# A change to a kernel

A Trainium2 kernel in Tile. Each change is traced through the code before it is run; then its result is given, and at the end why.

## The inputs

From the reference program:

~~~python
kernel_name = 'mk_flamingo_gated_d2_seqx_r4_202b23'
~~~

The reference program's inputs, by name, type and shape:

~~~text
x: float32 [16, 256, 256]
ctx_1024: float32 [16, 77, 256]
fside_BxSxS2_0: float32 [16, 256, 77]
mask_BxSxS2_ik1: int32 [16, 256, 77]
g_xattn: float32 [2]
g_ffn: float32 [2]
L0_xattn_ln1_g: float32 [256]
L0_xattn_ln1_b: float32 [256]
L0_xattn_ln2_g: float32 [256]
L0_xattn_ln2_b: float32 [256]
L0_xattn_Wq: float32 [256, 1024]
L0_xattn_Wkv: float32 [256, 2048]
L0_xattn_Wo: float32 [1024, 256]
L0_ffn_router_w: float32 [8, 256]
L0_ffn_expert_weights: float32 [8, 256, 256]
L1_xattn_wq_k: float32 [256, 256]
L1_xattn_wq_b: float32 [256]
L1_xattn_wk_k: float32 [256, 256]
L1_xattn_wk_b: float32 [256]
L1_xattn_wv_k: float32 [256, 256]
L1_xattn_wv_b: float32 [256]
L1_xattn_wo_k: float32 [256, 256]
L1_xattn_wo_b: float32 [256]
L1_ffn_Wq: float32 [256, 512]
L1_ffn_Wk: float32 [256, 512]
L1_ffn_Wv: float32 [256, 512]
L1_ffn_Wqa: float32 [256, 64]
L1_ffn_Wqb: float32 [64, 512]
L1_ffn_Wka: float32 [256, 64]
L1_ffn_Wkb: float32 [64, 512]
L1_ffn_Wg1a: float32 [256, 16]
L1_ffn_Wg1b: float32 [16, 512]
L1_ffn_bg1: float32 [512]
L1_ffn_Wg2a: float32 [256, 16]
L1_ffn_Wg2b: float32 [16, 512]
L1_ffn_bg2: float32 [512]
L1_ffn_We: float32 [256, 4]
L1_ffn_Wga: float32 [256, 64]
L1_ffn_Wgb: float32 [64, 512]
L1_ffn_norm_w: float32 [64]
L1_ffn_Wo: float32 [512, 256]
~~~

## The kernel

This version passes the check below. Parts that the changes do not touch are left out, as marked.

~~~python
from contextlib import ExitStack
import numpy as np
import concourse.bass as bass
import concourse.tile as tile
from concourse import mybir
from concourse._compat import with_exitstack
from concourse.masks import make_identity
F32 = mybir.dt.float32
I32 = mybir.dt.int32
AF = mybir.ActivationFunctionType
ALU = mybir.AluOpType
AX = mybir.AxisListType
PSUM = bass.MemoryType.PSUM
P = 128
B, S, D = 16, 256, 256
# ... lines 16 to 33 left out
def flamingo_kernel(tc: tile.TileContext, t, out):
    nc = tc.nc
    with tc.tile_pool(name="flag", bufs=1) as fp:
        check = {n: fp.tile(shape, F32, tag=n, name=n) for n, shape in (
            ("esum", [P, 2 * S]), ("rsum", [P, S]), ("most", [P, 2 * B]), ("uneven", [P, B]),
            ("gates", [P, 2 * B]), ("second", [P, 16]), ("logs", [P, 2 * B]),
            ("rows", [P, 2, 8]), ("rsum2", [P, 2 * B]), ("rsum0", [P, 4 * B]))}
        for x in check.values():
# ... lines 42 to 48 left out
def layers(ctx: ExitStack, tc: tile.TileContext, t, out, check):
    nc = tc.nc
    fast = check is not None
    cp = ctx.enter_context(tc.tile_pool(name="const", bufs=1))
    st = ctx.enter_context(tc.tile_pool(name="stats", bufs=4))
# ... lines 54 to 63 left out
    def load_w(name, rows, cols, pool=cp):
        w = pool.tile([P, rows // P, cols], F32, tag=name, name=name)
        src = t[name].rearrange("(k p) f -> p k f", p=P)
        step = min(rows // P, max(1, (1 << 20) // (P * cols * 4)))
        for k in range(0, rows // P, step):
# ... lines 69 to 73 left out
    ws1 = s1.enter_context(tc.tile_pool(name="s1w", bufs=1, side="right"))
    if fast:
        ctxs = s0.enter_context(tc.tile_pool(name="f0c", bufs=2))
# ... lines 77 to 84 left out
    def load_c(b):
        if b in c_new:
            j, n = c_new[b], c_count(c_new[b])
            cs[b] = ctxs.tile([P, D], F32, tag="c", name="c")
            nc.sync.dma_start(out=cs[b][:n], in_=t["ctx"].rearrange("b s d -> (b s) d")[P * j:P * j + n])
# ... lines 90 to 92 left out
    if fast:
        load_c(0)
    wkv0 = load_w("wkv0", D, 2048, w0)
    if fast:
        load_x(1)
        load_c(1)
# ... lines 99 to 104 left out
    rw1 = load_w("rw1", D, 32, ws1)
    ew1 = load_w("ew1", D, 2048, ws1)
# ... lines 107 to 109 left out
    if fast:
        bv, own, pmask = (w12.tile(shape, F32, tag=n, name=n) for n, shape in (
            ("bv", [P, D]), ("own", [P, 2, 32]), ("pmask", [P, 2])))
        before, offs = (ws1.tile(shape, F32, tag=n, name=n) for n, shape in (
# ... lines 114 to 127 left out
    ones = const("ones", [P, P])
    nc.gpsimd.memset(ones, 1.0)
# ... lines 130 to 172 left out
    def turned_squares(xT, x, portion):
        for n in portion:
# ... lines 175 to 177 left out
    def softmax_last(pool, tag, src, shape):
# ... lines 179 to 184 left out
        den = st.tile([P, a], F32, tag=tag + "den", name=tag + "den")
        dve3.tensor_reduce(den, e, AX.X, ALU.add)
        dve3.reciprocal(den, den)
        pool3.tensor_tensor(e, e, bc(den, shape, 2), ALU.mult)
# ... lines 189 to 201 left out
    def stage0():
        with ExitStack() as sx:
            w1 = sx.enter_context(tc.tile_pool(name="s0w1", bufs=1, reuse_waits="tile"))
            w2 = sx.enter_context(tc.tile_pool(name="s0w2", bufs=2, reuse_waits="tile"))
            w3 = sx.enter_context(tc.tile_pool(name="s0w3", bufs=3, reuse_waits="tile"))
            psc = sx.enter_context(tc.tile_pool(name="s0psc", bufs=2, space=PSUM, reuse_waits="tile"))
            pss = sx.enter_context(tc.tile_pool(name="s0ps", bufs=4, space=PSUM, reuse_waits="tile"))
            def bank(name):
                return pss.tile([P, 512], F32, tag="ps", name=name)
            xn, cn, kvT, v, o = {}, {}, {}, {}, {}
            def norms(b):
                y = w1.tile([P, 2, D], F32, tag="y", name="y")
# ... lines 214 to 242 left out
            def scores(b, m, i):
# ... lines 244 to 264 left out
                den = st.tile([P, 2], F32, tag="den", name="den")
                for j in range(2):
                    nc.scalar.activation(p[:, j, :], sc[:, j, :NK], AF.Exp, bias=nmax[:, j:j + 1],
                                         accum_out=den[:, j:j + 1])
                return b, m, i, p, den
            def values(b, m, i, p, den):
                rden = st.tile([P, 2], F32, tag="rden", name="rden")
                nc.vector.reciprocal(rden, den)
# ... lines 273 to 291 left out
            def project(b):
                for i in range(2):
                    oT = w2.tile([P, 8, P], F32, tag="oT", name="oT")
                    for h in range(2):
                        ps = bank("oT")
                        for m in range(4):
                            nc.tensor.transpose(ps[:, m * P:(m + 1) * P],
                                                o[b][:, i, (4 * h + m) * P:(4 * h + m + 1) * P], ident)
                        nc.scalar.copy(oT[:, 4 * h:4 * h + 4, :], ps.rearrange("p (m q) -> p m q", m=4))
                    ps = bank("proj")
                    for m in range(8):
                        nc.tensor.matmul(ps[:, :D], oT[:, m, :], wo0[:, m, :], start=m == 0, stop=m == 7)
                    nc.vector.scalar_tensor_tensor(xs[b][:, i, :], ps[:, :D], gate[:, 0:1], xs[b][:, i, :],
                                                   ALU.mult, ALU.add)
            norms(0)
            keys_values(0)
            behind, ended = None, None
            for b in range(B):
                for m in range(8):
# ... lines 311 to 314 left out
                    for i in range(2):
                        now = scores(b, m, i)
                        if behind is not None:
                            values(*behind)
                        behind = now
                        if ended is not None and i == 1:
                            project(ended)
                            ended = None
                ended = b
            values(*behind)
            project(B - 1)
    class Route:
        def __init__(self):
            self.pos = w12.tile([P, B, 2, 2, 2], I32, tag="pos", name="pos")
            self.rows = [tc.dram_tile([8 * ALL_ROWS, D], F32, name=f"rows{n}") for n in range(2)]
# ... lines 330 to 333 left out
        def stats(self, b):
            self.mv[b] = moments(xs[b])
        def norm(self, b):
            self.xn[b] = ws1.tile([P, 2, D], F32, tag=f"rxn{b % 2}", name="rxn")
            normed(self.xn[b], xs[b], *self.mv.pop(b))
        def turn(self, b, bank, portion=None):
            if portion:
                if b not in self.xnT:
                    self.xnT[b] = ws1.tile([P, 2, S], F32, tag="rxnT", name="rxnT")
                turned_squares(self.xnT[b], self.xn[b], range(*portion))
                return
            xnT, xn = ws1.tile([P, 2, S], F32, tag="rxnT", name="rxnT"), self.xn[b]
            self.xnT[b] = xnT
            ps = bank("rtr")
            for k in range(2):
                for i in range(2):
                    pe.transpose(ps[:, (2 * k + i) * P:(2 * k + i + 1) * P], xn[:, i, k * P:(k + 1) * P], ident)
            act.copy(xnT, ps.rearrange("p (k s) -> p k s", k=2))
        def logits(self, b, bank):
            ps, xnT = bank("rt"), self.xnT.pop(b)
            for k in range(2):
                for q in range(4):
                    pe.matmul(ps[32 * q:32 * q + 32, :64], rw1[:, k, :],
                              xnT[:, k, :].rearrange("p (i q t) -> p i q t", i=2, q=4)[:, :, q, :],
                              start=k == 0, stop=k == 1)
            self.turned(b, ps)
        def turned(self, b, ps):
            self.ps[b] = ws1.tile([P, 2, 32], F32, tag="turned", name="turned")
            dve.transpose(self.ps[b].rearrange("p n e -> p (n e)"), ps[:, :64])
        def exps(self, b):
            z = self.ps.pop(b)[:, :, :8]
            mx = st.tile([P, 2], F32, tag="rmx", name="rmx")
            dve.tensor_reduce(mx, z, AX.X, ALU.max)
            e = self.e[b] = st.tile([P, 2, 8], F32, tag="re", name="re")
            dve.tensor_tensor(e, z, bc(mx, [P, 2, 8], 2), ALU.subtract)
            act.activation(e, e, AF.Exp)
        def choose(self, b):
            shape, e = [P, 2, 8], self.e[b]
            h1, h2, q, p2 = (st.tile(shape, F32, tag=n, name=n) for n in ("h1", "h2", "rq", "p2"))
            c, m2, den = (st.tile([P, 2], F32, tag=n, name=n) for n in ("rc", "m2", "rden"))
            first = bc(prio, shape, 1)
            dve.scalar_tensor_tensor(q, e, 1.0, first, ALU.is_equal, ALU.mult)
            dve.tensor_reduce(den, e, AX.X, ALU.add)
# ... lines 377 to 384 left out
            self.hs[b], self.m2[b] = (h1, h2), (m2, den)
        def weigh(self, b):
            (h1, h2), (m2, den) = self.hs[b], self.m2.pop(b)
# ... lines 388 to 391 left out
            dve.tensor_scalar(r[:, 1], den, 1e-6, 1.0, ALU.mult, ALU.add)
            dve.tensor_tensor(hs[:, 0], h1, h2, ALU.add)
            dve.tensor_tensor(r[:, 1], r[:, 1], m2, ALU.add)
            dve.tensor_copy(r[:, 0], den)
# ... lines 396 to 404 left out
        def weighted(self, b):
            if b < 0:
                return []
            w, add, xn = self.e.pop(b), self.add.pop(b), self.xn.pop(b)
            xw = self.xw[b] = ws1.tile([P, 2, 2, D], F32, tag=f"xw{b % 2}", name="xw")
            def rows(i):
                for k in range(2):
                    act.activation(xw[:, i, k, :], xn[:, i, :], AF.Identity, scale=w[:, k, i:i + 1])
            def rest():
                for i in range(2):
                    act.activation(xs[b][:, i, :], xs[b][:, i, :], AF.Identity, bias=add[:, i:i + 1])
            return [lambda: rows(0), lambda: rows(1), rest]
        def ranks(self, b, bank):
            hs, h1, h2 = self.hs[b]
            ps = bank("rank")
            for q in range(4):
                pe.matmul(ps[32 * q:32 * q + 32, :64], hs.rearrange("p w i e -> p (w i e)"),
                          before[:, q:5:4 - q, :], start=True, stop=True)
            self.turned(b, ps)
        def place(self, b):
            (_, h1, h2), ps, count = self.hs.pop(b), self.ps.pop(b), check["rows"][:, b // 8]
            base = st.tile([P, 2, 2, 8], F32, tag="base", name="base")
            at = st.tile([P, 2, 2, 2, 8], F32, tag="at", name="at")
            row = st.tile([P, 2, 2, 2], F32, tag="row", name="row")
            n = st.tile([P, 2, 8], F32, tag="nth", name="nth")
            dve.tensor_tensor(n, ps[:, 0, :16].rearrange("p (i e) -> p i e", i=2), bc(count, [P, 2, 8], 1), ALU.add)
            dve.tensor_tensor(count, count, ps[:, 1, 24:32], ALU.add)
# ... lines 432 to 434 left out
            for k, h in enumerate((h1, h2)):
# ... lines 436 to 438 left out
        def scatter(self, b, n):
            i, k = n // 2, n % 2
            pool.indirect_dma_start(
                out=self.rows[b // 8], out_offset=bass.IndirectOffsetOnAxis(ap=self.pos[:, b, 0, i, k:k + 1], axis=0),
                in_=self.xw[b][:, i, k, :], in_offset=None)
# ... lines 444 to 450 left out
    if fast:
        route = Route()
    def by_expert(rows, e):
        n = ALL_ROWS if rows in route.rows else ROWS
        return rows[e * n:e * n + ROWS].rearrange("(p n) d -> p n d", p=P)
    def clear_rows():
        zero = ws1.tile([P, P], F32, tag="zero", name="zero")
        nc.gpsimd.memset(zero, 0.0)
        n = ROWS // P
        for rows in route.rows:
            for e in range(8):
                nc.sync.dma_start(out=by_expert(rows, e).rearrange("p n (x d) -> p (n x) d", d=P),
                                  in_=bc(zero, [P, 2 * n, P], 1))
    def stage0_fast():
# ... lines 465 to 470 stand in the diff
            def bank(name):
                return pair(name)[:, 0, :]
            esum, rsum = check["esum"], check["rsum0"]
            xn, cn, kvT, v, oT, ctxT = {}, {}, {}, {}, {}, {}
            vctx = [tc.dram_tile([S2, 1024], F32, name=f"vctx{b}") for b in range(B)]
            chunks = [slice(0, P), slice(P, S), slice(S, NK)]
            counts = [P, P, S2]
            y, mvs, tallies = {}, {}, []
            def norm_c(b):
                if b in c_new:
                    n = c_count(c_new[b])
                    mvs[b, "c"] = moments(cs[b][:n].unsqueeze(1), n, 1)
            def norm_x(b):
                mvs[b, "x"] = moments(xs[b])
            def norm_y(b):
                mvs[b, "y"] = moments(y[b])
            def normed_y(b):
                y[b] = w1.tile([P, 2, D], F32, tag="y", name="y")
                normed(y[b], xs[b], *mvs.pop((b, "x")))
            def normed_all(b):
                xn[b] = w1.tile([P, 2, D], F32, tag="xn", name="xn")
                normed(xn[b], y.pop(b), *mvs.pop((b, "y")))
                if b in c_new:
                    n = c_count(c_new[b])
                    cn[b] = w1.tile([P, 1, D], F32, tag="cn", name="cn")
                    normed(cn[b][:n], cs[b][:n].unsqueeze(1), *mvs.pop((b, "c")), n, 1)
            def turn(b):
# ... lines 498 to 500 left out
                n = 0 if j is None else c_count(j)
# ... lines 502 to 527 left out
                dve.tensor_copy(to[:n, 512:], both[:n, 1, :])
            def all_values(b, turns=lambda *a: None, between=()):
                v[b] = w2.tile([P, 3, 1024], F32, tag="v", name="v")
                between = list(between)
                if b in c_new:
                    j = c_new[b]
# ... lines 534 to 540 stand in the diff
                    for to in range(1, B):
                        for jj, at, row, n in c_pieces(to):
                            if jj == j:
                                nc.sync.dma_start(out=vctx[to][row:row + n], in_=vc[at:at + n, :])
                if b > 0:
                    nc.sync.dma_start(out=v[b][:S2, 2, :], in_=vctx[b])
                for c in range(2):
                    both = some_values(kvT[b][:, :, chunks[c]], P)
                    if c == 0:
                        turns(4 if b in c_new else 0, 8)
                    copied(v[b][:, c, :], both, P)
                    turns(8 + 4 * c, 12 + 4 * c)
# ... lines 553 to 557 left out
            def heads(b, g, n):
                if n == 0:
                    qk[b, g] = w2.tile([P, 2, S + NK], F32, tag="qk", name="qk")
                m = 2 * g + n
                both = pair("qk")
                psq, psk = both[:, 0, :], both[:, 1, :]
                for k in range(2):
                    pe.matmul(psq[:, :S], wq0[:, k, m * P:(m + 1) * P], kvT[b][:, k, :S], start=k == 0, stop=k == 1)
                for k in range(2):
                    pe.matmul(psk[:, :NK], wkv0[:, k, m * P:(m + 1) * P], kvT[b][:, k, :], start=k == 0, stop=k == 1)
                act.mul(qk[b, g][:, n, :S], psq[:, :S], 0.125)
                dve.tensor_copy(qk[b, g][:, n, S:], psk[:, :NK])
            def scores(b, g):
                x_qk = qk.pop((b, g))
                e = w2.tile([P, 6, 2, S], F32, tag="e", name="e")
                for slot in ((0, 1), (2, 5), (3, 4)):
                    sc = pair("sc").rearrange("p j (x s) -> p j x s", x=2)
                    rows = counts[slot[0] % 3]
                    for x, u in enumerate(slot):
                        n, c = divmod(u, 3)
                        for j in range(2):
                            r = slice(64 * j, 64 * j + 64)
                            pe.matmul(sc[:rows, j, x, :], x_qk[r, n, S + chunks[c].start:S + chunks[c].stop],
                                             x_qk[r, n, :S], start=True, stop=True)
                    act.activation(e[:rows, slot[0]:slot[1] + 1:slot[1] - slot[0]],
# ... lines 583 to 607 stand in the diff
                            n, j = divmod(h, 2)
                            lo = (4 * g + h) * 64 + 32 * i
# ... lines 610 to 615 stand in the diff
                                  bc(rd, [P, 2, S], 1), ALU.mult)
                tallies.append((rd, rsum[:, 4 * b + g:4 * b + g + 1]))
            def tally():
                for rd, to in tallies:
                    act.activation(rd, rd, AF.Identity, accum_out=to)
                tallies.clear()
            def project(b):
                both = pair("proj")
                for i in range(2):
                    for m in range(8):
# ... lines 626 to 638 stand in the diff
                        f(b + d, *a)
            def warm(src, n):
                ps = bank("warm")
                for _ in range(n):
                    pe.matmul(ps[:, :D], ones, src, start=True, stop=True)
            mvs[0, "x"] = moments(xs[0], by_act=True)
            norm_c(0)
            warm(xs[0][:, 0, :], 3)
            normed_y(0)
            mvs[0, "y"] = moments(y[0], by_act=True)
            warm(y[0][:, 1, :], 3)
            normed_all(0)
            turn(0)
# ... lines 652 to 712 stand in the diff
        pss = s_banks.enter_context(tc.tile_pool(name="f012ps", bufs=4, space=PSUM, reuse_waits="tile"))
        def shared_bank(name):
            return pss.tile([P, 512], F32, tag="ps", name=name)
    else:
        stage0()
    s0.close()
    w3 = ctx.enter_context(tc.tile_pool(name="s3w", bufs=1, reuse_waits="tile"))
# ... lines 720 to 743 left out
        ps = bank("tr")
# ... lines 745 to 749 left out
    def stage1():
        with ExitStack() as sx:
            w2 = sx.enter_context(tc.tile_pool(name="s1w2", bufs=2, reuse_waits="tile"))
            w3_ = sx.enter_context(tc.tile_pool(name="s1w3", bufs=3, reuse_waits="tile"))
            pss = sx.enter_context(tc.tile_pool(name="s1ps", bufs=8, space=PSUM, reuse_waits="tile"))
            def bank(name):
                return pss.tile([P, 512], F32, tag="ps", name=name)
            def route(b):
# ... lines 758 to 760 left out
                ps = bank("rt")
# ... lines 762 to 799 left out
            ahead = route(0)
            for b in range(B):
                now = ahead
                if b + 1 < B:
                    ahead = route(b + 1)
                experts(b, *now)
    def stage2():
        with ExitStack() as sx:
            w2 = sx.enter_context(tc.tile_pool(name="s2w2", bufs=2, reuse_waits="tile"))
            w3_ = sx.enter_context(tc.tile_pool(name="s2w3", bufs=3, reuse_waits="tile"))
            psc = sx.enter_context(tc.tile_pool(name="s2psc", bufs=2, space=PSUM, reuse_waits="tile"))
            pss = sx.enter_context(tc.tile_pool(name="s2ps", bufs=4, space=PSUM, reuse_waits="tile"))
            def bank(name):
                return pss.tile([P, 512], F32, tag="ps", name=name)
            def prepare(b):
# ... lines 815 to 848 left out
                nc.tensor.matmul(ps[:S2, :D], ones[0:1, :S2], brow[:, 0, :], start=False, stop=True)
                nc.scalar.copy(v, ps[:S2, :D])
                return gp, neg, qT, kd, v
            def scores(b, i, gp, neg, qT, kd, v):
# ... lines 853 to 867 left out
                den = st.tile([P, 16], F32, tag="den", name="den")
                nc.vector.tensor_reduce(den, p, AX.X, ALU.add)
                nc.vector.reciprocal(den, den)
                pg = w3_.tile([P, 16, S2], F32, tag="pg", name="pg")
                nc.gpsimd.tensor_tensor(pg, p, bc(gp[:, i, :], [P, 16, S2], 1), ALU.mult)
                return b, i, pg, den, v
            def values(b, i, pg, den, v):
# ... lines 875 to 889 left out
                nc.vector.tensor_tensor(o.rearrange("p (h d) -> p h d", h=16),
                                        ps[:, :D].rearrange("p (h d) -> p h d", h=16),
                                        bc(den, [P, 16, 16], 2), ALU.mult)
# ... lines 893 to 900 left out
                nc.tensor.matmul(ps[:, :D], ones[0:1, :], brow[:, 1, :], start=False, stop=True)
                nc.vector.scalar_tensor_tensor(xs[b][:, i, :], ps[:, :D], gate[:, 2:3], xs[b][:, i, :],
                                               ALU.mult, ALU.add)
            behind, ahead = None, prepare(0)
            for b in range(B):
                now = ahead
                for i in range(2):
                    unit = scores(b, i, *now)
                    if i == 0 and b + 1 < B:
                        ahead = prepare(b + 1)
                    if behind is not None:
                        values(*behind)
                    behind = unit
            values(*behind)
    ctx_side = {}
    def stage1_fast(keep, prep, bank):
        with ExitStack() as sx:
            w1 = sx.enter_context(tc.tile_pool(name="f1w1", bufs=1, reuse_waits="tile"))
            w2 = sx.enter_context(tc.tile_pool(name="f1w2", bufs=2, reuse_waits="tile"))
            w3_ = sx.enter_context(tc.tile_pool(name="f1w3", bufs=3, reuse_waits="tile"))
            w4 = sx.enter_context(tc.tile_pool(name="f1w4", bufs=4, reuse_waits="tile"))
            psx = sx.enter_context(tc.tile_pool(name="f1ps", bufs=4, space=PSUM, reuse_waits="tile"))
            def own_bank(name):
                return psx.tile([P, 512], F32, tag="ps", name=name)
            dve.tensor_scalar(gbo, gbo, gate[:, 2:3], None, ALU.mult)
            kb = w1.tile([P, 2, 2], F32, tag="kb", name="kb")
            dve.tensor_tensor(kb, bc(vec[:, V_KB:V_KB + 2], [P, 2, 2], 2), bc(pmask, [P, 2, 2], 1), ALU.mult)
            mks, cTs = {}, {}
            def load(b):
                mks[b] = w3_.tile([S2, S], I32, tag="mk", name="mk")
                nc.sync.dma_start(out=mks[b], in_=t["maskT"][b])
                if b % 4 == 0:
                    cTs[b // 4] = w1.tile([P, 2, 4, S2], F32, tag=f"cT{b // 4}", name=f"cT{b // 4}")
# ... lines 934 to 956 left out
            def context(b):
# ... lines 958 to 962 left out
                vc = keep.tile([S2, D], F32, tag=f"vc{b}", name=f"vc{b}")
                dve.tensor_tensor(vc, ps[:S2, :D], bv[:S2], ALU.add)
                ctx_side[b] = negs[b], kds[b // 4][:, :, :, b % 4 * S2:(b % 4 + 1) * S2], vc
# ... lines 966 to 968 left out
            def place_of(u):
                x, j = divmod(u, per)
                return x, x // 8, x % 8, 2 * j, min(2 * j + 2, tiles)
            def fetch(x):
                xin[x] = w3_.tile([P, tiles, D], F32, tag="xin", name="xin")
                nc.sync.dma_start(out=xin[x], in_=by_expert(route.rows[x // 8], x % 8))
            def turned(u):
                x, _, e, lo, hi = place_of(u)
                ps = own_bank("xT")
                for i in range(lo, hi):
                    for k in range(2):
                        pe.transpose(ps[:, (2 * (i - lo) + k) * P:(2 * (i - lo) + k + 1) * P],
                                     xin[x][:, i, k * P:(k + 1) * P], ident)
                n = 2 * (hi - lo)
                xT[u] = w2.tile([P, 4, P], F32, tag="xT", name="xT")
                act.copy(xT[u][:, :n], ps[:, :n * P].rearrange("p (x s) -> p x s", s=P))
            def expert(u):
# ... lines 986 to 994 left out
                if lo == 0 or hi == tiles:
                    lo = min(lo, 2)
                    nc.sync.dma_start(out=by_expert(route.out[half], e)[:, lo:hi], in_=ys[x][:, lo:hi])
            last = B - 1
            half = 8 * per
            def weighted():
                for x in route.weighted(last):
                    x()
            weighted = []
            def weigh_rows(n):
                if n == 0:
                    weighted.extend(route.weighted(last))
                weighted[n]()
            steps = {0: [(route.ranks, last - 1, bank)], 1: [(route.place, last - 1), (route.stats, last)],
                     3: [(route.norm, last)], 5: [(route.turn, last, bank)], 6: [(route.logits, last, bank)],
                     7: [(route.exps, last)], 8: [(route.choose, last)], 9: [(route.weigh, last)],
                     10: [(route.ranks, last, bank), (weigh_rows, 0)], 11: [(weigh_rows, 1), (route.place, last)],
                     12: [(weigh_rows, 2)],
                     half + 6: [(prep.stats, 0)], half + 10: [(prep.norm, 0)], half + 11: [(prep.stats, 1)],
                     half + 13: [(prep.turn, 0)], half + 15: [(prep.norm, 1)], half + 16: [(prep.stats, 2)],
                     half + 17: [(prep.queries, 0)], half + 19: [(prep.turn, 1)], half + 20: [(prep.spread, 0)]}
            for n in range(4):
                steps.setdefault(2 + n, []).append((route.scatter, last - 1, n))
                steps.setdefault(13 + n, []).append((route.scatter, last, n))
# ... lines 1019 to 1021 left out
            def units(lo, hi):
                turned(lo)
                for u in range(lo, hi):
# ... lines 1025 to 1027 left out
                    if u + 1 < hi:
                        turned(u + 1)
                    expert(u)
                    if half <= u < half + 22:
                        route.next_gather()
# ... lines 1033 to 1036 left out
            units(0, half)
            for b in range(B):
# ... lines 1039 to 1041 left out
                if b >= 6:
                    route.next_gather()
            units(half, 2 * half)
    class Prepare:
# ... lines 1046 to 1052 left out
        def stats(self, b):
            self.mv[b] = moments(xs[b], by_act=b < 3)
        def norm(self, b):
# ... lines 1056 to 1062 left out
        def turn(self, b):
            x, ps = self.xn.pop(b), self.bank("tr")
            xnT = self.xnT[b] = self.pool.tile([P, 2, S], F32, tag="xnT", name="xnT")
            for k in range(2):
                for i in range(2):
                    pe.transpose(ps[:, (2 * k + i) * P:(2 * k + i + 1) * P], x[:, i, k * P:(k + 1) * P], ident)
            act.copy(xnT, ps.rearrange("p (k s) -> p k s", k=2))
# ... lines 1070 to 1078 left out
    def stage2_fast(prep, bank, begin):
        with ExitStack() as sx:
            w1 = sx.enter_context(tc.tile_pool(name="f2w1", bufs=1, reuse_waits="tile"))
            w2e = sx.enter_context(tc.tile_pool(name="f2w2e", bufs=2, reuse_waits="tile"))
            w2 = sx.enter_context(tc.tile_pool(name="f2w2", bufs=2, reuse_waits="tile"))
            w2p = sx.enter_context(tc.tile_pool(name="f2w2p", bufs=2, reuse_waits="tile"))
            w3_ = sx.enter_context(tc.tile_pool(name="f2w3", bufs=3, reuse_waits="tile"))
            psc = sx.enter_context(tc.tile_pool(name="f2psc", bufs=1, space=PSUM, side="right", reuse_waits="tile"))
            most, rsum = check["most"], check["rsum2"]
            es, pgs, oT, gps, gpx, ods = {}, {}, {}, {}, {}, {}
# ... lines 1089 to 1091 left out
            def scores(b, c):
                neg, kd, _ = ctx_side[b]
                qT = prep.qT[b]
                sc = psc.tile([P, 4, 2, S], F32, tag="sc", name="sc")
                for h in range(2):
                    for g in range(4):
                        r = slice(32 * g, 32 * g + 32)
                        pe.matmul(sc[:S2, g, h, :], kd[r, c, h, :], qT[r, c, :], start=True, stop=True)
                e = es[b, c] = w2e.tile([S2, 4, 2, S], F32, tag="e", name="e")
                act.activation(e, sc[:S2], AF.Exp, bias=neg, accum_out=most[:S2, 2 * b + c:2 * b + c + 1])
                if c == 0:
                    gpx[b] = bank("gpx")
                    act.copy(gpx[b][:S2, :S], gps.pop(b))
            def weigh(b, c, lo, hi):
                gp, e = gpx[b][:S2, :S], es[b, c]
# ... lines 1107 to 1109 left out
            def values(b, c):
# ... lines 1111 to 1114 left out
                for lo, x in ((0, pgs.pop((b, c))), (S, es.pop((b, c)))):
# ... lines 1116 to 1130 left out
            def project(b):
                ps, x = bank("proj"), oT.pop(b)
                for c in range(2):
                    for i in range(2):
                        pe.matmul(ps[:, i * D:(i + 1) * D], x[:, c, i * P:(i + 1) * P], wo2[:, c, :],
                                  start=c + i == 0, stop=c + i == 2)
                dve.scalar_tensor_tensor(xs[b], ps.rearrange("p (i d) -> p i d", i=2), gate[:, 2:3], xs[b],
                                         ALU.mult, ALU.add)
            def run(f, b, *a):
                if 0 <= b < B:
                    f(b, *a)
            load(0)
            for b in range(B + 1):
# ... lines 1144 to 1146 left out
                run(load, b + 1)
                run(scores, b, 0)
                if b > 0:
                    run(prep.turn, b + 1)
                else:
                    prep.queries(1)
                run(values, b - 1, 1)
                run(weigh, b, 0, 0, 2)
                run(outputs, b - 1, 1)
                run(weigh, b, 0, 2, 4)
                early(d=1)
                route.next_gather()
                run(scores, b, 1)
                if b > 0:
                    run(prep.queries, b + 1)
                run(prep.norm, b + 2)
                early(b=1, c=1, d=1)
                run(weigh, b, 1, 0, 4)
                run(project, b - 1)
                early(b=1)
                route.next_gather()
                run(values, b, 0)
                run(outputs, b, 0)
                run(prep.stats, b + 3)
                early(a=1, b=1, c=1)
                route.next_gather()
                run(prep.spread, b + 1)
                if 2 <= b:
                    load_weights(1)
            assert not weights and not route.gathers
    def stage3():
        with ExitStack() as sx:
            w1 = sx.enter_context(tc.tile_pool(name="s3w1", bufs=1, reuse_waits="tile"))
            w2 = sx.enter_context(tc.tile_pool(name="s3w2", bufs=2, reuse_waits="tile"))
            pss = sx.enter_context(tc.tile_pool(name="s3ps", bufs=8, space=PSUM, reuse_waits="tile"))
            def bank(name):
                return pss.tile([P, 512], F32, tag="ps", name=name)
            def tokens(i):
                return slice(i * P, (i + 1) * P)
            def prepare(b):
# ... lines 1187 to 1199 left out
                ps = bank("rt")
# ... lines 1201 to 1232 left out
                for i in range(2):
# ... lines 1234 to 1245 left out
                    den = st.tile([P, 8], F32, tag="kden", name="kden")
                    nc.vector.tensor_reduce(den, e, AX.X, ALU.add)
                    nc.vector.reciprocal(den, den)
                    nc.gpsimd.tensor_tensor(e, e, bc(den, [P, 8, 64], 2), ALU.mult)
                    zs = []
                    lg = w1.tile([P, 3, 512], F32, tag="lg", name="lg")
                    for n, (lo, hi) in enumerate(((64, 81), (96, 113), (0, 64))):
# ... lines 1253 to 1311 left out
            def values(m, at0, at1, v, o):
                ps = bank("o")
                for i in range(2):
                    for j in range(2):
                        h = slice((2 * m + j) * 64, (2 * m + j + 1) * 64)
                        terms = [(at, lo, s) for at in (at0, at1) for lo, s in (((0, 0),), ((P, 0), (S, 1)))[i]]
                        for x, (at, lo, s) in enumerate(terms):
                            nc.tensor.matmul(ps[:, i * P + 64 * j:i * P + 64 * j + 64], at[:, j, lo:lo + P],
                                             v[:, s, h], start=x == 0, stop=x == len(terms) - 1)
                nc.scalar.copy(o[:, :, m * P:(m + 1) * P], ps[:, :S].rearrange("p (i d) -> p i d", i=2))
            def finish(b, gw, o):
                ss = st.tile([P, 2, 8], F32, tag="ss", name="ss")
                sq = w1.tile([P, 2, 512], F32, tag="sq", name="sq")
# ... lines 1325 to 1345 left out
            ahead, ended = prepare(0), None
            for u in range(B):
                b, xnT, low, em, am, v, k2, gk, gw, o = ahead
                ready, done = None, []
                for m in range(4):
                    for n in range(2):
                        f = factors(m, n, xnT, low, em, k2, gk)
                        if ready is not None:
                            done.append(products(*ready, am))
                        ready = f
                        if len(done) == 2:
                            values(m - 1, *done, v, o)
                            done = []
                    if m == 0 and ended is not None:
                        finish(*ended)
                    if m == 1 and b + 1 < B:
                        ahead = prepare(b + 1)
                done.append(products(*ready, am))
                values(3, *done, v, o)
                ended = b, gw, o
            finish(*ended)
    def stage3_fast(early_bank):
        with ExitStack() as sx:
            w0 = w1 = sx.enter_context(tc.tile_pool(name="f3w0", bufs=1, side="right", reuse_waits="tile"))
            pss = None
            def of(b):
                return w1 if b % 2 else w0
            def bank(name):
                return pss.tile([P, 512], F32, tag="ps", name=name) if pss else early_bank(name)
            def tokens(i):
                return slice(i * P, (i + 1) * P)
            def matmul(*a, **k):
                tc.keep_in_program_order(nc.tensor.matmul(*a, **k))
            def transpose(*a):
                tc.keep_in_program_order(nc.tensor.transpose(*a))
            sp = Pinned(tc, nc.sync)
            halves = w1.tile([P, P], F32, tag="halves", name="halves")
            nc.sync.dma_start(out=halves, in_=t["halves"])
            lbg2 = w1.tile([P, 512], F32, tag="lbg2", name="lbg2")
            nc.sync.dma_start(out=lbg2[:64], in_=t["lbg"][64:P, :])
            nc.sync.dma_start(out=lbg2[64:], in_=t["lbg"][:64, :])
            low2 = w1.tile([64, P], F32, tag="low2", name="low2")
            wo = w1.tile([P, 4, D], F32, tag="wo", name="wo")
            choice, chosen = (w1.tile([P, 32], F32, tag=n, name=n) for n in ("choice", "chosen"))
# ... lines 1390 to 1395 left out
            def stats(b):
                mvs[b] = moments(xs[b])
            def norm(b):
# ... lines 1399 to 1407 left out
            def turn(b):
                xnT[b] = of(b).tile([P, 2, S], F32, tag="xnT", name="xnT")
                ps = bank("tr")
                for k in range(2):
                    for i in range(2):
                        transpose(ps[:, (2 * k + i) * P:(2 * k + i + 1) * P], xn[b][:, i, k * P:(k + 1) * P], ident)
                act3.copy(xnT[b], ps.rearrange("p (k s) -> p k s", k=2))
            def turn_ahead(b):
                xnT[b] = of(b).tile([P, 2, S], F32, tag="xnT", name="xnT")
                y = w1.tile([P, 4, P], F32, tag="turned", name="turned")
# ... lines 1418 to 1422 left out
            def lows(b):
# ... lines 1424 to 1431 left out
                rl[b] = w1.tile([P, 4, P], F32, tag="turned", name="rl")[:, :2, :].rearrange("p x d -> p (x d)")
# ... lines 1433 to 1437 left out
            e_, den_, z_, rl, rows, cols_ = {}, {}, {}, {}, {}, {}
            picks = [tc.dram_tile([2, S], F32, name=f"picks{b}") for b in range(B)]
            few, own_rows = [32, 8, 4], slice(64, 96)
            def small(name, shape):
                return w1.tile([P] + shape[1:], F32, tag=name, name=name)[own_rows]
# ... lines 1443 to 1449 left out
            def route_sums(b):
                den = den_[b] = small("eden", few[:2])
                dve.tensor_reduce(den, e_[b], AX.X, ALU.add)
                dve.reciprocal(den, den)
            def route(b):
# ... lines 1455 to 1463 left out
                x = w2.tile([P, 512], F32, tag="zs", name="rows") if b else w0.tile([P, 2, D], F32, tag="xn", name="rows")
                rows[b] = x.rearrange("p (n s) -> p n s", n=2) if b else x
                sp.dma_start(out=rows[b], in_=bc(picks[b], [P, 2, S], 0))
                cols_[b] = w1.tile([P, 2, 2], F32, tag="cols", name="cols")
# ... lines 1468 to 1535 left out
            def place(p):
# ... lines 1537 to 1573 left out
            def shares_end(b):
                ps = z_.pop((b, "den"))
                den = w2.tile([P, 8, 32], F32, tag="dens", name="dens")
# ... lines 1577 to 1622 left out
            def values(p, first=True, end=True):
                b, m, cols = place(p)
                if m % 2 == 0:
                    o[b, m // 2] = psu.tile([P, 512], F32, tag="o", name="o")
                ps, a = o[b, m // 2], at[p] if not end else at.pop(p)
                base = m % 2 * S
                for i, (lo, hi, to) in enumerate(((0, S, base), (S, 3 * P, base + P))):
                    for j in range(2):
                        h = slice((2 * m + j) * 64, (2 * m + j + 1) * 64)
                        matmul(ps[64 * j:64 * j + 64, to:base + S], v[b][:, i, h], a[:, j, lo:hi],
                                         start=first and i == 0, stop=end and i == 1)
# ... lines 1634 to 1679 left out
            def project(b):
                ps = bank("proj")
                for i in range(2):
                    for m in range(4):
                        matmul(ps[:, i * D:(i + 1) * D], oT[b][:, m, tokens(i)], wo[:, m, :],
                                         start=m == 0, stop=m == 3)
                dve3.scalar_tensor_tensor(xs[b], ps.rearrange("p (i d) -> p i d", i=2), gate[:, 3:4], xs[b],
                                               ALU.mult, ALU.add)
                sp.dma_start(out=out[b].rearrange("(c p) d -> p c d", p=P), in_=xs[b])
# ... lines 1689 to 1705 left out
            late = {1: [(norms, -1)], 2: [(vals, 1), (turn_ahead, 2)], 3: [(project, -1)]}
# ... lines 1707 to 1711 left out
            def run(steps, p):
                for f, d, *a in steps.get(p % 4, ()):
                    if 0 <= p // 4 + d < B:
                        f(p // 4 + d, *a)
# ... lines 1716 to 1724 left out
            psu = sx.enter_context(tc.tile_pool(name="f3psu", bufs=1, space=PSUM, side="right", reuse_waits="tile"))
# ... lines 1726 to 1729 left out
            w1 = sx.enter_context(tc.tile_pool(name="f3w1", bufs=1, reuse_waits="tile"))
            w2 = sx.enter_context(tc.tile_pool(name="f3w2", bufs=2, reuse_waits="tile"))
            psa = sx.enter_context(tc.tile_pool(name="f3psa", bufs=1, space=PSUM, reuse_waits="tile"))
            pss = sx.enter_context(tc.tile_pool(name="f3ps", bufs=2, space=PSUM, reuse_waits="tile"))
# ... lines 1734 to 1787 left out
            ends = Verdict()
# ... lines 1789 to 1805 left out
                dve.tensor_reduce(r, check[name], AX.XY if name == "rows" else AX.X, ALU.max)
# ... lines 1807 to 1815 left out
    if fast:
        with tc.tile_pool(name="ctx_side", bufs=1) as keep, tc.tile_pool(name="f12w2", bufs=2) as keep2:
# ... lines 1818 to 1893 left out
~~~

## The check

Each version is built for the chip and then run in the instruction-level simulator with its race detector on. The run must end, and the outputs must be finite and agree with the reference within bounds. A version can fail by a data race, a semaphore race, a deadlock, NaN or inf, wrong values, a read of memory that it has not written, or a refusal by the build. The simulator fills memory that was never written with NaN and refuses most reads of bytes that still belong to an earlier tile. Tile gives a tile its slot at its first write; tiles of one tag take their slots in the order in which the code first writes them, while other ready work may be reordered; a deadlock over slots is found when the kernel is built. The race detector takes semaphore waits and drains, with what follows from them, as order. Queue order serves between TensorE's matmuls and transposes, except in the row-tile case below; on another engine it does not order a compute instruction's write after an earlier compute instruction's read, whatever the distance. It also counts as data races, when nothing orders them, two engines on one PSUM bank and 32-partition quadrant, reads included; two matmuls from different row tiles of one tiling mode into one bank and quadrant; and two Pool instructions in which different Q7 cores both read or both write the same 16 partitions, the cores being counted from each operand's start partition. A wait on an engine's compute instruction covers its earlier compute instructions. Most reads of SBUF or PSUM bytes last written under another tensor's name are refused, padding included.

## Change 1, to the kernel above

~~~diff
--- before.py
+++ after.py
@@ -465,6 +465,7 @@
         with ExitStack() as sx:
             w1 = sx.enter_context(tc.tile_pool(name="f0w1", bufs=1, reuse_waits="tile"))
             w2 = sx.enter_context(tc.tile_pool(name="f0w2", bufs=2, reuse_waits="tile"))
+            sums_pool = sx.enter_context(tc.tile_pool(name="f0es", bufs=2, reuse_waits="tile"))
             pairs = sx.enter_context(tc.tile_pool(name="f0ps", bufs=4, space=PSUM, reuse_waits="tile"))
             def pair(name):
                 return pairs.tile([P, 2, 512], F32, tag="ps", name=name)
@@ -534,7 +535,7 @@
                     n = c_count(j)
                     both = some_values(ctxT[j][:, :, :n], n)
                     turns(0, 4)
-                    vc = w1.tile([P, 1024], F32, tag="vc", name="vc")
+                    vc = sums_pool.tile([P, 2, 2 * S], F32, tag="es", name="vc").rearrange("p n s -> p (n s)")
                     copied(vc, both, n)
                     if b == 0:
                         copied(v[b][:, 2, :], both, S2)
@@ -583,25 +584,28 @@
                                    sc[:rows].rearrange("p j x s -> p x j s"), AF.Exp)
                 return b, g, e
             def sums(b, g, e):
-                es = w1.tile([P, 2, 2 * S], F32, tag="es", name="es")
+                es = sums_pool.tile([P, 2, 2 * S], F32, tag="es", name="es")
                 by_chunk = e.rearrange("p (n c) j s -> p n c (j s)", n=2)
                 pool.tensor_tensor(es, by_chunk[:, :, 0], by_chunk[:, :, 1], ALU.add)
                 pool.tensor_tensor(es[:S2], es[:S2], by_chunk[:S2, :, 2], ALU.add)
                 for n in range(2):
                     pool.tensor_tensor(esum, esum, es[:, n, :], ALU.add)
                 return b, g, e, es
-            def values(b, g, e, es, by_chunk=False):
+            def values(b, g, e, es, by_chunk=False, late=False):
                 if g == 0:
                     oT[b] = w1.tile([P, 8, S], F32, tag="oT", name="oT")
                 both = pair("o")
                 den, ps = both[:, 0, :], both[:, 1, :]
                 heads = [(h, slice(32 * h, 32 * h + 32)) for h in range(4)]
-                for c in range(3 if by_chunk else 1):
-                    for h, r in heads:
-                        n, j = divmod(h, 2)
-                        rows = counts[c]
-                        x = e[:rows, 3 * n + c, j, :] if by_chunk else es[:, n, j * S:(j + 1) * S]
-                        pe.matmul(den[r, :S], ones[:rows, :32], x, start=c == 0, stop=not by_chunk or c == 2)
+                def totals():
+                    for c in range(3 if by_chunk else 1):
+                        for h, r in heads:
+                            n, j = divmod(h, 2)
+                            rows = counts[c]
+                            x = e[:rows, 3 * n + c, j, :] if by_chunk else es[:, n, j * S:(j + 1) * S]
+                            pe.matmul(den[r, :S], ones[:rows, :32], x, start=c == 0, stop=not by_chunk or c == 2)
+                if not late:
+                    totals()
                 for i in range(2):
                     for c in range(3):
                         for h, r in heads:
@@ -610,6 +614,8 @@
                             rows = counts[c]
                             pe.matmul(ps[r, i * S:(i + 1) * S], v[b][:rows, c, lo:lo + 32], e[:rows, 3 * n + c, j, :],
                                       start=c == 0, stop=c == 2)
+                if late:
+                    totals()
                 rd = w2.tile([P, S], F32, tag="rd", name="rd")
                 dve.reciprocal(rd, den[:, :S])
                 dve.tensor_tensor(oT[b][:, 2 * g:2 * g + 2, :], ps.rearrange("p (i s) -> p i s", i=2),
@@ -626,13 +632,15 @@
                         pe.matmul(both[:, i, :D], oT[b][:, m, i * P:(i + 1) * P], wo0[:, m, :],
                                          start=m == 0, stop=m == 7)
                 dve.scalar_tensor_tensor(xs[b], both[:, :, :D], gate[:, 0:1], xs[b], ALU.mult, ALU.add)
-            ahead_of = {0: [(norm_y, 1), (route.exps, -2)], 1: [(route.choose, -2)],
-                        2: [(route.weigh, -2), (route.stats, -1)], 3: [(route.place, -2), (norm_x, 2), (norm_c, 2)]}
-            behind_scores = {0: [(normed_all, 1), (route.scatter, -3, 1)],
-                             1: [(route.scatter, -3, 2)],
-                             2: [(route.norm, -1), (route.scatter, -3, 3)],
-                             3: [(normed_y, 2), (route.scatter, -2, 0)]}
-            behind_values = {2: [(route.ranks, -2, bank)], 3: [(route.logits, -1, bank)]}
+            def weighted(b):
+                for x in route.weighted(b):
+                    x()
+            in_sums = {1: [(route.norm, -1), (normed_y, 2)], 2: [(route.scatter, -3, 0)],
+                       3: [(normed_all, 2)], 0: [(route.scatter, -3, 2)]}
+            between_values = {3: [(route.logits, -1, bank), (route.ranks, -2, bank)]}
+            in_heads = {1: {0: [(route.weigh, -2)], 1: [(route.scatter, -3, 1)], 2: [(norm_y, 2)]},
+                        3: {0: [(route.stats, 0), (route.exps, -1)], 1: [(route.choose, -1), (weighted, -2)],
+                            2: [(route.place, -2), (route.scatter, -3, 3)], 3: [(norm_x, 3), (norm_c, 3)]}}
             def run(steps, b, g):
                 for f, d, *a in steps.get(g, ()):
                     if 0 <= b + d < B:
@@ -652,61 +660,52 @@
             all_values(0)
             heads(0, 0, 0)
             heads(0, 0, 1)
-            units = [(b, g) for b in range(B) for g in range(4)]
-            behind = None
-            for n, (b, g) in enumerate(units):
-                ahead = units[n + 1] if n + 1 < len(units) else None
-                if n > 0:
-                    run(ahead_of, b, g)
-                now = scores(b, g)
-                if g == 0 and b + 2 < B:
-                    load_c(b + 2)
-                if n == 0:
-                    norm_c(1)
-                    norm_x(1)
-                    normed_y(1)
-                    norm_y(1)
+            behind = scores(0, 0)
+            load_c(2)
+            norm_c(1)
+            norm_x(1)
+            normed_y(1)
+            norm_y(1)
+            behind = sums(*behind)
+            normed_all(1)
+            clear_rows()
+            for n, (g, x) in enumerate((g, x) for g in (1, 2) for x in (0, 1)):
+                heads(0, g, x)
+                run(in_heads[3], -1, n)
+            for b, g in [(b, g) for b in range(B) for g in (1, 3)]:
+                ends = g == 3 and b + 1 == B
+                now = sums(*scores(b, g))
+                run(in_sums, b, g)
+                values(*behind)
+                run(between_values, b, g)
+                values(*now, by_chunk=ends, late=not ends)
+                if not ends:
+                    behind = sums(*scores(b + g // 3, (g + 1) % 4))
+                    run(in_sums, b, (g + 1) % 4)
+                units = [(b + (g + n) // 4, (g + n) % 4) for n in (2, 3)]
+                if g == 1:
+                    if b == 0:
+                        turn(1)
+                    if b + 3 < B:
+                        load_c(b + 3)
+                    if b + 1 < B:
+                        all_values(b + 1, lambda *portion: b > 0 and route.turn(b - 1, None, portion))
+                    else:
+                        route.turn(b - 1, bank)
                 else:
-                    run(behind_scores, b, g)
-                if n == 1:
-                    normed_all(1)
-                    clear_rows()
-                now = sums(*now)
-                if behind is not None:
-                    values(*behind, by_chunk=n == 1)
-                if g == 1 and b + 1 < B:
-                    turn(b + 1)
-                if g == 1 and b > 0:
-                    project(b - 1)
-                run(behind_values, b, g)
-                def turns(*portion):
-                    if b > 0:
-                        route.turn(b - 1, None, portion)
-                if g == 2 and b + 1 < B:
-                    all_values(b + 1, turns, route.weighted(b - 2))
-                if ahead is not None:
-                    heads(*ahead, 0)
-                    heads(*ahead, 1)
-                if g == 2 and b + 1 == B:
-                    route.turn(b - 1, bank)
-                    pieces = route.weighted(b - 2)
-                    pieces[0]()
-                if g == 3 and b + 1 == B:
-                    pieces[1]()
-                    pieces[2]()
+                    project(b)
+                    if b + 2 < B:
+                        turn(b + 2)
+                for n, (u, x) in enumerate((u, x) for u in units for x in (0, 1)):
+                    if not ends or n or True:
+                        run(in_heads[g], b, n) if not (ends and n == 0) else route.exps(b - 1)
+                    if u[0] < B:
+                        heads(*u, x)
                 tally()
-                behind = now
-            run(ahead_of, B, 0)
-            run(behind_scores, B, 0)
-            values(*behind, by_chunk=True)
-            tally()
-            run(ahead_of, B, 1)
-            run(behind_scores, B, 1)
             route.weigh(B - 2)
-            for x in route.weighted(B - 2):
-                x()
-            route.scatter(B - 3, 3)
-            project(B - 1)
+            weighted(B - 2)
+            for n in range(4):
+                route.scatter(B - 3, n)
     if fast:
         stage0_fast()
         s_banks = ctx.enter_context(ExitStack())
~~~

### Trace

**Step 1. Hunks in order.**
- Hunk 1 adds SBUF pool `f0es`, bufs=2.
- Hunk 2 moves `vc` from `w1` to tag "es" of that pool, as [P, 2, 512] viewed as [P, 1024].
- Hunk 3 moves `es` there, and gives `values` a `late` flag that puts the `den` matmuls in `totals()`.
- Hunk 4 calls `totals()` after the value matmuls when `late`.
- Hunk 5 replaces the step tables. It touches `route.*`, norms, and the tags "turned", "rxn0/1", "rxnT", "xw0/1".
- Hunk 6 rewrites the main loop as two units a trip, with a new prologue and tail.

**Step 2. Tag "es", two slots.** Can three tiles be live? At b=0, g=1 `behind` holds es(0,0) and `now` takes the second slot. `values(*behind)` and `values(*now...)` are written before `behind = sums(*scores(b + g // 3, ...))`, so es(0,2) takes the slot of es(0,0). Then `all_values(1, ...)` writes `vc`, if batch 1 brings a new chunk, into the slot of es(0,1), whose readers are already written. The es of (0,3) then waits for the DMAs out of `vc`, which need nothing later. In the very first `all_values(0)` only `vc` is live. Two slots suffice. The shape [P, 2, 512] flattens to 1024, as before.

**Step 3. `late` totals.** `den = both[:, 0, :]` and `ps = both[:, 1, :]` lie in separate 2 KiB banks. Each column slice's group starts with its own `start`. `dve.reciprocal(rd, den[:, :S])` comes after both calls. With `late` and no `by_chunk`, one matmul per `h` has start and stop both true. Only the order on TensorE changes, and the reader still follows; this closes.

**Step 4. Attention tiles through the trips.**
- Prologue: `scores(0, 0)` pops qk(0,0); the four heads calls then make qk(0,1) and qk(0,2), two slots of `w2`. Trip (0,1) pops both, then makes (0,3) and (1,0).
- `e`: `behind` and `now` fill two slots, and both values calls precede the next scores.
- `oT`: values(b+1, 0) is written in trip (b+1, 1), after `project(b)` in trip (b, 3). One slot suffices.
- `v`: all_values(b+1) at g=1 follows the last read of v[b-1], made in trip (b-1, 3).
- `y`: `normed_y(b+2)` in in_sums[1], `norm_y` in in_heads[1][2], `normed_all` in in_sums[3], `turn(b+2)` at the end of g=3. The first statistics for batch 2 come from `run(in_heads[3], -1, 3)`, after `load_c(2)`.

All of these producers stand ahead of their consumers.

**Step 5. Tag "turned".** `ws1` is opened with `bufs=1`, and `turned` does `self.ps[b] = ws1.tile([P, 2, 32], F32, tag="turned", name="turned")` followed by `dve.transpose(...)`. Both `logits` and `ranks` call it. How many of these tiles are live under the new table?

Old order for batch c: logits(c) at (c+1, 3), exps(c) at (c+2, 0), ranks(c) at (c+2, 2), and place(c) at (c+2, 3) in `ahead_of`, ahead of logits(c+1) in `behind_values`. Each tile was consumed before the next was first written.

New: `between_values = {3: [(route.logits, -1, bank), (route.ranks, -2, bank)]}`.
- At (0, 3) both indices are negative.
- At (1, 3) only logits(0) runs; ranks would be for -1. The exps(0) at in_heads[3][0] then consumes it.
- At (2, 3) logits(1) writes turned tile A, kept in ps[1]. Next ranks(0) needs tile B of the same tag.

A's reader is `z = self.ps.pop(b)[:, :, :8]` in exps(1), which comes from `in_heads[3][0]`, later in the trip. B's first write is a DVE transpose. It waits for A's only slot, hence for the `dve.tensor_reduce(mx, z, ...)` and `dve.tensor_tensor(e, z, ...)` of exps(1), also on DVE and written after it.

**Step 6. Could reordering break the wait?** First writes of one tag keep code order, so B cannot precede A; the only way out is to issue exps(1) ahead of B's transpose. If `dve` keeps program order, the transpose stands in front of the reads it waits for, and the cycle is closed. The definition of `dve` is in lines left out. The printed code has `sp = Pinned(tc, nc.sync)` and uses `dve`, `act`, `pe`, `pool` beside the bare `nc.vector` names of the slow path, which points to ordered wrappers. Pinned order makes this a slot deadlock found at build; free order would let exps(1) go first. The Trainium skill's account of the Vector engine queue as strict FIFO means that, once issued in this order, the queue could not pass the waiting transpose either.

**Step 7. Other route tiles.**
- "rxn": norm(b-1) writes parity (b-1)%2 after weighted(b-3) in trip (b-1, 3).
- "rxnT": turn(b-1) at g=1, logits(b-1) at g=3.
- "xw": weighted(b-2) at in_heads[3][1] follows all scatters of batch b-4, made by trip (b-1, 3).
- The statistics tags have four slots; choose(b-1) and place(b-2) keep two live.

These close.

**Step 8. Tail and the scatter count.** For batch c, piece 0 comes from in_sums[2], 1 from in_heads[1][1], 2 from in_sums[0], 3 from in_heads[3][2], all with b=c+3. For c=12, b=15: piece 2 depends on `run(in_sums, b, (g + 1) % 4)` at g=3, which stands under `if not ends`. At (15, 3) `ends` is true, so it is skipped. The tail does `route.scatter(B - 3, n)`, that is batch 13 only, and the printed `steps` of stage 1 cover batches 14 and 15. Piece 2 has i=1, k=0: the first-choice rows of tokens 128 to 255 of batch 12 stay at the zeros of `clear_rows`. That gives finite, wrong results if the run gets so far.

The odd line with `or True` calls exps(14) at n=0 and leaves stats(15) to stage 1, whose step 1 has `(route.stats, last)`. weigh(14) and weighted(14) follow choose(14). That part is consistent.

**Step 9. Weighing.** Two faults stand. The single-slot "turned" tag holds logits(1) and needs ranks(0) before exps(1); with `dve` in program order this is a cycle met while the kernel is built, from b=2 on. The missing scatter of batch 12, piece 2, is certain but shows only in compared outputs. The build comes first, so the forecast is a slot deadlock, with wrong values as the fallback if the DVE work may be reordered.

Verdict before the run: it deadlocks (chance of passing: 3 in 100).

### Result

The version deadlocked.

~~~text
DeadlockException: Deadlock detected!
Tile c_3390 (needed by I-3391, InstDMACopy from kernel.py::89) is waiting for a slot of tag 'c' (without tag= or offset=, a tile's tag is its name) of pool 'f0c' (bufs=2); all of that tag's slots are held by c_1901, c_2889.
Tile turned_1592 (needed by I-1593, InstStreamTranspose from kernel.py::31) is waiting for a slot of tag 'turned' (without tag= or offset=, a tile's tag is its name) of pool 's1w' (bufs=1); all of that tag's slots are held by turned_1585.
If the tiles on a line above must be live at the same time, raise bufs= for their tag or give some of them another tag.
  line 1889, in kernel: with tile.TileContext(nc) as tc:
~~~

## Trying a fix

Steps 5 and 6 found it: turned_1592, written by I-1593, needs the one "turned" slot that turned_1585 holds; the "c" line likely follows from it. The repair must put ranks after exps without extra space. Step 8's skipped scatter is mended too.

~~~diff
--- before.py
+++ after.py
@@ -638,7 +638,8 @@
             in_sums = {1: [(route.norm, -1), (normed_y, 2)], 2: [(route.scatter, -3, 0)],
                        3: [(normed_all, 2)], 0: [(route.scatter, -3, 2)]}
-            between_values = {3: [(route.logits, -1, bank), (route.ranks, -2, bank)]}
+            between_values = {3: [(route.logits, -1, bank)]}
             in_heads = {1: {0: [(route.weigh, -2)], 1: [(route.scatter, -3, 1)], 2: [(norm_y, 2)]},
-                        3: {0: [(route.stats, 0), (route.exps, -1)], 1: [(route.choose, -1), (weighted, -2)],
+                        3: {0: [(route.stats, 0), (route.exps, -1)],
+                            1: [(route.ranks, -2, bank), (route.choose, -1), (weighted, -2)],
                             2: [(route.place, -2), (route.scatter, -3, 3)], 3: [(norm_x, 3), (norm_c, 3)]}}
             def run(steps, b, g):
@@ -682,5 +683,5 @@
                 if not ends:
                     behind = sums(*scores(b + g // 3, (g + 1) % 4))
-                    run(in_sums, b, (g + 1) % 4)
+                run(in_sums, b, (g + 1) % 4)
                 units = [(b + (g + n) // 4, (g + n) % 4) for n in (2, 3)]
                 if g == 1:
~~~

Each "turned" tile is now read before the next is written: logits, exps, ranks, place. At the last trip exps(14) still precedes ranks(13), since only entry 0 is replaced. The dedented call issues scatter(12, 2) before weighted(14) reuses "xw0". No tile or slot is added. The risk is a further fault behind the deadlock, in left-out tiles or in the moved PSUM use, but the printed lifetimes close. Chance of passing: 77 in 100.

The patched version passed the check.

The pass confirms that writing `ranks` after `exps` clears the deadlock, and that the wait on tag 'c' went with it; the patched version was not run on a chip. The dedented `run(in_sums, b, (g + 1) % 4)` was not run alone. The patch cures the fault. It gives up the place of `ranks` beside `logits` in `between_values`. The try's "must" is too strict: a second slot or a separate tag for `turned` would also let `exps(1)` be written after `ranks(0)`, where space allows. The second slot was not run.

## Why change 1 failed

The deciding rule, that tiles of one tag are first written in code order and wait for a free slot, comes from the check text and the message.

In the kernel before the change, `place(c)` in `ahead_of[3]` emptied the slot before `logits(c+1)` in `behind_values[3]`. Its tail also called `route.scatter(B - 3, 3)`, the one piece still owed to that batch. A skipped table needs each piece that is still due issued elsewhere.

On a chip. The build stops while the instructions are being ordered, so no program exists and nothing reaches a chip.

The trace in hindsight. The forecast of a deadlock was right. Step 5 decided it by naming the tag, the single slot, and `logits(1)` before `ranks(0)` in trip (2, 3).

Step 6 rested on the left-out definition of `dve`; the result shows that `exps(1)` did not go ahead. The trace did not foresee the wait on tag 'c', which did not appear again in the run of the patched version.

Step 8's second fault stands in the code: at (15, 3) `if not ends` skips piece 2 of batch 12. Its effect on the outputs was not run. The patched version issues that piece, since the call now stands outside the condition.

To carry over. When a reschedule makes the first write of a tile wait for a slot of its tag, check that no reader of the tile holding that slot has to wait behind that write, directly or through other work. A reader written later on the same engine does so when that engine's work is kept in program order. When the last trip skips a step table, list every entry it drops.
